# A change to a kernel

A Trainium2 kernel in Tile for eight cores. Each change is traced through the code before it is run; then its result is given, and at the end why.

## The inputs

From the reference program:

~~~python
kernel_name = 'mk_perceiver_d1_seqx_r8_f3d151'
~~~

The reference program's inputs, by name, type and shape, before any split over the cores:

~~~text
x: bfloat16 [32, 32, 256]
ctx_512: bfloat16 [32, 257, 64]
L0_xattn_Wq: bfloat16 [2048, 256]
L0_xattn_w_kc_q: bfloat16 [16, 128, 192]
L0_xattn_w_kc_kv: bfloat16 [16, 128, 64]
L0_xattn_W_qr: bfloat16 [16, 192, 64]
L0_xattn_W_kr: bfloat16 [16, 64, 64]
L0_xattn_Wo: bfloat16 [256, 2048]
L0_attn_wq_codes: bfloat16 [256, 2048]
L0_attn_wq_scales: bfloat16 [8, 2048]
L0_attn_bq: bfloat16 [2048]
L0_attn_wk_codes: bfloat16 [256, 2048]
L0_attn_wk_scales: bfloat16 [8, 2048]
L0_attn_bk: bfloat16 [2048]
L0_attn_wv_codes: bfloat16 [256, 2048]
L0_attn_wv_scales: bfloat16 [8, 2048]
L0_attn_bv: bfloat16 [2048]
L0_attn_wo_codes: bfloat16 [2048, 256]
L0_attn_wo_scales: bfloat16 [64, 256]
L0_attn_bo: bfloat16 [256]
L0_ffn_router_weight: bfloat16 [64, 256]
L0_ffn_gate_up_proj: bfloat16 [64, 256, 192]
L0_ffn_down_proj: bfloat16 [64, 96, 256]
~~~

## The kernel

This version passes the check below.

~~~python
import numpy as np
import concourse.bass as bass
from concourse import mybir
from concourse.kernels.custom_comms.mesh import tile_mesh_allgather_device
from concourse.masks import make_identity
BF = mybir.dt.bfloat16
F16 = mybir.dt.float16
F32 = mybir.dt.float32
ACT = mybir.ActivationFunctionType
OP = mybir.AluOpType
AX = mybir.AxisListType
ALL = ("core_a", "core_b", "hbm")
GROUPS = [list(range(8))]
def input_shard_spec():
    return {
        "x": (ALL, None, None),
        "ctx_512": (ALL, None, None),
        "L0_xattn_Wq": (ALL, None),
        "L0_xattn_w_kc_q": (ALL, None, None),
        "L0_xattn_w_kc_kv": (ALL, None, None),
        "L0_xattn_W_qr": (ALL, None, None),
        "L0_xattn_W_kr": (ALL, None, None),
        "L0_xattn_Wo": (None, ALL),
        "L0_attn_wq_codes": (None, ALL),
        "L0_attn_wq_scales": (None, ALL),
        "L0_attn_wk_codes": (None, ALL),
        "L0_attn_wk_scales": (None, ALL),
        "L0_attn_wv_codes": (None, ALL),
        "L0_attn_wv_scales": (None, ALL),
        "L0_attn_wo_codes": (ALL, None),
        "L0_attn_wo_scales": (ALL, None),
    }
def _dram(ap, offset, dims):
    base = ap[tuple(slice(None) for _ in ap.shape)]
    return bass.AP(base.tensor, offset, dims)
def _rope():
    dim, n = 64, 257
    inv = 1.0 / 10000.0 ** (np.arange(0, dim, 2, dtype=np.float32) / dim)
    fr = np.arange(n, dtype=np.float32)[:, None] * inv[None, :]
    sin = np.repeat(np.sin(fr), 2, axis=-1)
    cos = np.repeat(np.cos(fr), 2, axis=-1)
    sin[:, :32] *= -1.0
    return np.concatenate([cos, sin], axis=1).astype(np.float32)
def kernel(tc, ins, outs):
    nc = tc.nc
    out = outs[0]
    rope_d = nc.inline_tensor(_rope(), name="rope_tab")
    pre = np.zeros((8, 8), np.float32)
    for p in range(8):
        pre[p, :p] = 1.0 / 128.0
    pre_d = nc.inline_tensor(pre, name="pre_tab")
    E = mybir.EngineType
    with (
        tc.sbuf_pool(name="const", bufs=1) as cp,
        tc.sbuf_pool(name="wk", bufs=2) as wk,
        tc.psum_pool(name="ps", bufs=3) as ps,
        tc.manual_schedule(engines={E.PE, E.Activation, E.DVE}),
    ):
        turn = [0]
        def bank(k=None, dt=F32):
            if k is None:
                k = turn[0] % 7
                turn[0] += 1
            return ps.tile([128, 512 if dt == F32 else 1024], dt, name="bank", tag=f"bank{k}", bufs=1)
        accb = ps.tile([128, 512], F32, name="accb", tag="acc", bufs=1)
        def spin(n, bk=None):
            dst = accb[:, 256:512] if bk is None else bank(bk)[:, 0:256]
            for _ in range(n):
                nc.tensor.matmul(dst, lhsT=zz[:, 0:128], rhs=zz[:], start=True, stop=True)
        def spin_into(n, into):
            for _ in range(n):
                nc.tensor.matmul(into, lhsT=zz[:, 0:128], rhs=zz[:], start=False, stop=False)
        def split(hi, lo, src):
            nc.scalar.copy(out=hi, in_=src)
            nc.vector.tensor_tensor(out=lo, in0=src, in1=hi, op=OP.subtract)
        def gather(dst, src, stream):
            tile_mesh_allgather_device(tc, dst, src, "R p f -> S p R f", replica_groups=GROUPS, stream=stream)
        def load(dst, src):
            return nc.sync.dma_start(out=dst, in_=src)
        pid = nc.sync.partition_id()
        bz = cp.tile([128, 2304], BF, name="bz")
        zz = cp.tile([128, 256], BF, name="zz")
        nc.vector.memset(zz[:], 0.0)
        spin(10)
        nc.vector.memset(bz[:], 0.0)
        x_sb = cp.tile([128, 256], BF, name="x_sb")
        wq = cp.tile([128, 2, 256], BF, name="wq")
        wkq = cp.tile([128, 2, 192], BF, name="wkq")
        wkr = cp.tile([64, 2, 64], BF, name="wkr")
        wqr = cp.tile([96, 2, 2, 64], BF, name="wqr")
        nc.scalar.dma_start(out=wkq[:], in_=ins["L0_xattn_w_kc_q"][:, :, :].rearrange("h k q -> k h q"))
        nc.scalar.dma_start(out=x_sb[:], in_=ins["x"][:, :, :].flatten().rearrange("(p f) -> p f", p=128))
        half = cp.tile([128, 1], F32, name="half")
        nc.vector.memset(half[:], -0.5)
        dummy = cp.tile([128, 1], F32, name="dummy")
        nc.scalar.activation(out=dummy[:], in_=half[:], func=ACT.Exp)
        load(wqr[:], ins["L0_xattn_W_qr"][:, :, :].rearrange("h (c q) r -> q h c r", c=2))
        load(wkr[:], ins["L0_xattn_W_kr"][:, :, :].rearrange("h d r -> d h r"))
        load(wq[:], ins["L0_xattn_Wq"][:, :].rearrange("(h k) d -> k h d", h=2))
        ctx = ins["ctx_512"]
        kv = cp.tile([128, 4, 2, 64], BF, name="kv")
        for c in range(2):
            load(kv[:, :, c, :], ctx[:, 128 * c:128 * c + 128, :].rearrange("b p d -> p b d"))
        tab = cp.tile([128, 2, 128], F32, name="tab")
        load(tab[:], rope_d[0:256, :].rearrange("(c p) f -> p c f", c=2))
        wkv = cp.tile([128, 2, 64], BF, name="wkv")
        nc.scalar.dma_start(out=wkv[:], in_=ins["L0_xattn_w_kc_kv"][:, :, :].rearrange("h k d -> k h d"))
        wo = cp.tile([128, 2, 256], BF, name="wo")
        nc.scalar.dma_start(out=wo[:], in_=ins["L0_xattn_Wo"][:, :].rearrange("(c o) k -> o c k", c=2))
        kvx = cp.tile([128, 4, 64], BF, name="kvx")
        load(kvx[:], _dram(ctx, 256 * 64, [[0, 128], [257 * 64, 4], [1, 64]]))
        tabx = cp.tile([128, 128], F32, name="tabx")
        load(tabx[:], _dram(rope_d, 256 * 128, [[0, 128], [1, 128]]))
        cod = cp.tile([128, 4, 2, 256], BF, name="cod", tag="s9")
        scales = {}
        for i, n in enumerate("qkv"):
            load(cod[:, i], ins[f"L0_attn_w{n}_codes"][:, :].rearrange("(p c) f -> p c f", c=2))
            scales[n] = cp.tile([128, 256], BF, name=f"scales_{n}")
            load(scales[n][:], _dram(ins[f"L0_attn_w{n}_scales"], 0, [[256, 8], [0, 16], [1, 256]]))
        load(cod[:, 3], ins["L0_attn_wo_codes"][:, :].rearrange("(h k) f -> k h f", h=2))
        scales["o"] = cp.tile([128, 2, 256], BF, name="scales_o")
        for h in range(2):
            load(scales["o"][:, h, :], _dram(ins["L0_attn_wo_scales"], h * 4 * 256, [[256, 4], [0, 32], [1, 256]]))
        load(bz[0:1, 0:2048], ins["L0_attn_bq"][:].unsqueeze(0))
        load(bz[0:1, 2048:2304], ins["L0_attn_bo"][:].unsqueeze(0))
        bv = cp.tile([16, 128], BF, name="bv")
        load(bv[:], ins["L0_attn_bv"][:].rearrange("(h k) -> h k", h=16))
        rw = cp.tile([64, 256], BF, name="rw")
        load(rw[:], ins["L0_ffn_router_weight"][:, :])
        prem = cp.tile([128, 8], F32, name="prem")
        load(prem[:], pre_d[bass.ds(pid, 1), :].to_broadcast([128, 8]))
        idf = cp.tile([128, 128], F32, name="idf")
        make_identity(nc, idf[:])
        ones = cp.tile([128, 128], BF, name="ones")
        nc.vector.memset(ones[:], 1.0)
        e0 = cp.tile([128, 128], BF, name="e0")
        nc.vector.memset(e0[:], 0.0)
        nc.vector.memset(e0[0:1, :], 1.0)
        idb = cp.tile([128, 128], BF, name="idb")
        nc.vector.tensor_copy(out=idb[:], in_=idf[:])
        def norm_s(xin):
            st = wk.tile([128, 6], F32, name="bnst", tag="bnst")
            nc.vector.bn_stats(out=st[:], in_=xin)
            mv = wk.tile([128, 2], F32, name="bnmv", tag="bnmv")
            nc.vector.bn_aggr(out=mv[:], in_=st[:])
            rs = wk.tile([128, 1], F32, name="rstd", tag="rstd")
            nc.vector.tensor_scalar(out=mv[:, 1:2], in0=mv[:, 1:2], scalar1=1e-5, scalar2=None, op0=OP.add)
            op = nc.gpsimd.tensor_tensor(out=rs[:], in0=mv[:, 1:2], in1=half[:], op=OP.pow)
            return mv, rs, op
        def norm_x(xin, mv, rs):
            xn = wk.tile([128, 256], F32, name="xn", tag="xn", bufs=1)
            nc.vector.tensor_scalar(out=xn[:], in0=xin, scalar1=mv[:, 0:1], scalar2=rs[:], op0=OP.subtract, op1=OP.mult)
            return xn
        def norm_a(xin):
            mv, rs, _ = norm_s(xin)
            return norm_x(xin, mv, rs)
        def norm_b(xn, name, dt=BF, bk=5):
            pt = bank(bk)
            for c in range(2):
                nc.tensor.transpose(pt[:, 128 * c:128 * c + 128], xn[:, c:256:2], idf[:])
            hi = cp.tile([128, 2, 128], dt, name=name + "_hi")
            lo = cp.tile([128, 2, 128], BF, name=name + "_lo")
            split(hi[:].rearrange("p c t -> p (c t)"), lo[:].rearrange("p c t -> p (c t)"), pt[:, :256])
            return hi, lo
        mv1, rs1, pow1 = norm_s(x_sb[:])
        kdx = cp.tile([128, 4, 2, 64], F32, name="kdx", tag="s10")
        kcx = cp.tile([128, 4, 64], F32, name="kcx", tag="r1")
        rtx = cp.tile([128, 4, 64], F32, name="rtx", tag="r2")
        with tc.issue_after(pow1.ins):
            nc.gpsimd.tensor_tensor(out=kcx[:], in0=kvx[:], in1=tabx[:, 0:64].unsqueeze(1).to_broadcast([128, 4, 64]), op=OP.mult)
            for a, b in ((0, 32), (32, 0)):
                nc.gpsimd.tensor_tensor(out=rtx[:, :, a:a + 32], in0=kvx[:, :, b:b + 32], in1=tabx[:, 64 + a:96 + a].unsqueeze(1).to_broadcast([128, 4, 32]), op=OP.mult)
        kc = cp.tile([128, 4, 2, 64], F32, name="kc", tag="s7")
        rt = cp.tile([128, 4, 2, 64], F32, name="rt", tag="s8")
        kd = cp.tile([128, 4, 2, 2, 64], F32, name="kd", tag="s0")
        flat2 = lambda t: t.rearrange("p a b -> p (a b)")
        wrt = cp.tile([64, 512], BF, name="wrt")
        pk = bank(dt=BF)
        for h in range(2):
            for c in range(2):
                o = 96 * (2 * h + c)
                nc.tensor.transpose(pk[0:64, o:o + 96], wqr[:, h, c, :], idb[0:96, 0:96])
        for h in range(2):
            nc.tensor.transpose(pk[0:64, 384 + 64 * h:448 + 64 * h], wkr[:, h, :], idb[0:64, 0:64])
        nc.vector.tensor_copy(out=wrt[:], in_=pk[0:64, 0:512])
        xn1 = norm_x(x_sb[:], mv1, rs1)
        wkqt = cp.tile([96, 4, 128], BF, name="wkqt")
        pq_ = bank(dt=BF)
        for h in range(2):
            for c in range(2):
                o = 128 * (2 * h + c)
                nc.tensor.transpose(pq_[0:96, o:o + 128], wkq[:, h, 96 * c:96 * c + 96], idb[:])
        t1 = cp.tile([96, 2, 4, 64], BF, name="t1")
        p1 = bank()
        for h in range(2):
            for c in range(2):
                o = 64 * (2 * h + c)
                nc.tensor.matmul(p1[0:96, o:o + 64], lhsT=wrt[:, 96 * (2 * h + c):96 * (2 * h + c) + 96], rhs=wrt[:, 384 + 64 * h:448 + 64 * h], start=True, stop=True)
        nc.vector.tensor_copy(out=flat2(wkqt[:]), in_=pq_[0:96, 0:512])
        split(flat2(t1[:, 0]), flat2(t1[:, 1]), p1[0:96, 0:256])
        t2 = cp.tile([128, 2, 2, 64], BF, name="t2")
        p2_ = bank()
        for h in range(2):
            for k, (l, c) in enumerate(((0, 0), (0, 1), (1, 0), (1, 1))):
                nc.tensor.matmul(p2_[:, 64 * h:64 * h + 64], lhsT=wkqt[:, 2 * h + c, :], rhs=t1[:, l, 2 * h + c, :], start=(k == 0), stop=(k == 3))
        x1h, x1l = norm_b(xn1, "xa")
        nc.vector.tensor_tensor(out=kc[:], in0=kv[:], in1=tab[:, :, 0:64].unsqueeze(1).to_broadcast([128, 4, 2, 64]), op=OP.mult)
        split(flat2(t2[:, 0]), flat2(t2[:, 1]), p2_[:, 0:128])
        a_mine = cp.tile([128, 2, 2, 128], BF, name="a_mine")
        pa = bank()
        for c in range(2):
            for h in range(2):
                o = 128 * c + 64 * h
                for l in range(2):
                    nc.tensor.matmul(pa[:, o:o + 64], lhsT=wq[:, h, c:256:2], rhs=t2[:, l, h, :], start=(l == 0), stop=(l == 1))
        for a, b in ((0, 32), (32, 0)):
            nc.vector.tensor_tensor(out=rt[:, :, :, a:a + 32], in0=kv[:, :, :, b:b + 32], in1=tab[:, :, 64 + a:96 + a].unsqueeze(1).to_broadcast([128, 4, 2, 32]), op=OP.mult)
        split(flat2(a_mine[:, 0]), flat2(a_mine[:, 1]), pa[:, 0:256])
        def rope_add(b):
            nc.vector.tensor_tensor(out=kd[:, b], in0=kc[:, b].unsqueeze(2).to_broadcast([128, 2, 2, 64]), in1=rt[:, b].unsqueeze(2).to_broadcast([128, 2, 2, 64]), op=OP.add)
        wot = cp.tile([128, 2, 256], BF, name="wot")
        pw = bank(dt=BF)
        for h in range(2):
            for c in range(2):
                nc.tensor.transpose(pw[:, 256 * h + 128 * c:256 * h + 128 * c + 128], wo[:, c, 128 * h:128 * h + 128], idb[:])
        a_all = cp.tile([128, 8, 2, 2, 128], BF, name="a_all", tag="s3")
        gather(a_all[:].rearrange("p r l c m -> p r (l c m)"), a_mine[:].rearrange("p l c m -> p (l c m)"), "a")
        nc.scalar.copy(out=wot[:].rearrange("p h d -> p (h d)"), in_=pw[:, 0:512])
        for b in range(4):
            rope_add(b)
        kt_hi = cp.tile([128, 4, 258], BF, name="kt_hi")
        kt_lo = cp.tile([128, 4, 258], BF, name="kt_lo")
        ktp = []
        for bb in range(2):
            ktp.append(bank())
            for i in range(4):
                b, c = 2 * bb + i // 2, i % 2
                nc.tensor.transpose(ktp[bb][:, 128 * i:128 * i + 128], kd[:, b, c].rearrange("p r d -> p (r d)"), idf[:])
        b_mine = cp.tile([128, 2, 256], BF, name="b_mine")
        pb = bank()
        for h in range(2):
            nc.tensor.matmul(pb[64 * h:64 * h + 64, 0:256], lhsT=wkv[:, h, :], rhs=wot[:, h, :], start=True, stop=True)
        split(b_mine[:, 0], b_mine[:, 1], pb[:, 0:256])
        b_all = cp.tile([128, 8, 2, 256], BF, name="b_all", tag="s4")
        gather(b_all[:].rearrange("p r l m -> p r (l m)"), b_mine[:].rearrange("p l m -> p (l m)"), "b")
        trig = [i for i in nc.cur_bb.bb.instructions if "Trigger" in type(i).__name__][-1]
        w_mine = cp.tile([128, 4, 512], F16, name="w_mine", tag="s2")
        def dequant(i):
            n = "qkvo"[i]
            sc = scales[n][:] if n == "o" else scales[n][:].unsqueeze(1).to_broadcast([128, 2, 256])
            nc.vector.tensor_tensor(out=w_mine[:, i].rearrange("p (c f) -> p c f", c=2), in0=cod[:, i], in1=sc, op=OP.mult)
        nc.vector.tensor_tensor(out=kdx[:], in0=kcx[:].unsqueeze(2).to_broadcast([128, 4, 2, 64]), in1=rtx[:].unsqueeze(2).to_broadcast([128, 4, 2, 64]), op=OP.add)
        for bb in range(2):
            split(kt_hi[:, 2 * bb:2 * bb + 2, 0:256], kt_lo[:, 2 * bb:2 * bb + 2, 0:256], ktp[bb][:].rearrange("p (b k) -> p b k", b=2))
        px = bank()
        for b in range(4):
            nc.tensor.transpose(px[:, 2 * b:2 * b + 2], kdx[0:2, b].rearrange("p r d -> p (r d)"), idf[0:2, 0:2])
        split(kt_hi[:, :, 256:258], kt_lo[:, :, 256:258], px[:, 0:8].rearrange("p (b k) -> p b k", b=4))
        for i in range(4):
            dequant(i)
        spin(8)
        w_all = cp.tile([128, 8, 4, 2, 256], F16, name="w_all")
        gather(w_all[:].rearrange("p r l c m -> p r (l c m)"), w_mine[:].rearrange("p l m -> p (l m)"), "w")
        tri = cp.tile([128, 128], BF, name="tri")
        selm = cp.tile([128, 64, 32], BF, name="selm")
        selt = cp.tile([128, 8, 128], BF, name="selt")
        kv2 = cp.tile([128, 4, 2, 129], F16, name="kv2", tag="s9")
        kdx1 = cp.tile([128, 4, 65], F32, name="kdx1")
        with tc.issue_after(trig):
            nc.gpsimd.tensor_copy(out=kv2[:, :, :, 0:64], in_=kd[:, :, :, 0, :])
            nc.gpsimd.tensor_tensor(out=kv2[:, :, :, 65:129], in0=kd[:, :, :, 0, :], in1=kv2[:, :, :, 0:64], op=OP.subtract)
            nc.gpsimd.memset(kv2[:, :, :, 64:65], 1.0)
            nc.gpsimd.memset(kdx1[:, :, 64:65], 1.0)
            nc.gpsimd.tensor_copy(out=kdx1[:, :, 0:64], in_=kdx[:, :, 0, :])
            nc.gpsimd.memset(tri[:], 1.0)
            nc.gpsimd.affine_select(out=tri[:], in_=tri[:], compare_op=OP.is_gt, fill=0.0, base=0, pattern=[[1, 128]], channel_multiplier=-1)
            nc.gpsimd.tensor_copy(out=selm[:], in_=idb[:, 0:64].unsqueeze(2).to_broadcast([128, 64, 32]))
            nc.gpsimd.tensor_copy(out=selt[:], in_=prem[:].unsqueeze(2).to_broadcast([128, 8, 128]))
        qs = [cp.tile([128, 4, 8, 32], BF, name=f"qs{i}", tag=("s7", "s8")[i]) for i in range(2)]
        last = {}
        halves = [(slice(64 * s, 64 * s + 64), slice(64 - 64 * s, 128 - 64 * s)) for s in range(2)]
        pqs = {}
        def qa_mm(ph):
            for jj in range(2):
                pq = accb[:, 256 * jj:256 * jj + 256] if ph else bank(4 + jj)[:, 0:256]
                for j in range(2):
                    r = 4 * ph + 2 * jj + j
                    k = 0
                    for c in range(2):
                        for l, xx in ((0, x1h), (0, x1l), (1, x1h)):
                            last["qa"] = nc.tensor.matmul(pq[:, 128 * j:128 * j + 128], lhsT=a_all[:, r, l, c, :], rhs=xx[:, c, :], start=(k == 0), stop=(k == 5))
                            k += 1
                if ph == 0:
                    pqs[0, jj] = pq.rearrange("p (r b t) -> p b r t", r=2, b=4), slice(2 * jj, 2 * jj + 2)
            if ph == 1:
                pqs[1, 0] = accb[:].rearrange("p (r b t) -> p b r t", r=4, b=4), slice(4, 8)
        def qa_hi(ph):
            for jj in range(2 - ph):
                pqv, rs = pqs[ph, jj]
                for s, (hi, lo) in enumerate(halves):
                    nc.scalar.copy(out=qs[s][hi, :, rs, :], in_=pqv[hi])
        def qa_lo(ph):
            for s, (hi, lo) in enumerate(halves):
                for jj in range(2 - ph):
                    pqv, rs = pqs[ph, jj]
                    nc.vector.tensor_tensor(out=qs[s][lo, :, rs, :], in0=pqv[hi], in1=qs[s][hi, :, rs, :], op=OP.subtract)
        ct_hi = cp.tile([128, 8, 128], BF, name="ct_hi", tag="s5")
        ct_lo = cp.tile([128, 8, 128], BF, name="ct_lo", tag="s6")
        csb = cp.tile([128, 2, 4, 2, 64], F32, name="csb", tag="s1")
        st = [dict() for _ in range(8)]
        def s_mm(i):
            ph, b = divmod(i, 4)
            st[i]["sp"] = sp = [bank(2 * (i % 2) + s) for s in range(2)]
            for s in range(2):
                for k, kt in enumerate((kt_hi, kt_lo)):
                    nc.tensor.matmul(sp[s][:, 0:257], lhsT=qs[s][:, b, 4 * ph:4 * ph + 4, :].rearrange("p r t -> p (r t)"), rhs=kt[:, b, 0:257], start=(k == 0), stop=(k == 1))
        def s_max(i, mid=None):
            sp = st[i]["sp"]
            st[i]["nm"] = nm = wk.tile([128, 2], F32, name="nm", tag="nm", bufs=3)
            for s in range(2):
                nc.vector.tensor_reduce(out=nm[:, s:s + 1], in_=sp[s][:, 0:257], axis=AX.X, op=OP.max, negate=True)
                if s == 0 and mid is not None:
                    c_mul(mid)
        def s_exp(i, s):
            b, sp, nm = i % 4, st[i]["sp"], st[i]["nm"]
            if s == 0:
                st[i]["pp"] = wk.tile([128, 2, 258], F32, name="pp", tag="pp", bufs=3)
            pp = st[i]["pp"]
            nc.scalar.activation(out=pp[:, s, 0:257], in_=sp[s][:, 0:257], func=ACT.Exp, bias=nm[:, s:s + 1])
            if s == 1:
                st[i]["pr"] = pr = wk.tile([128, 2, 65], F32, name="pr", tag="pr", bufs=3)
                nc.gpsimd.tensor_tensor(out=pr[:], in0=kdx1[:, b:b + 1, :].to_broadcast([128, 2, 65]), in1=pp[:, :, 256:257].to_broadcast([128, 2, 65]), op=OP.mult)
        def t_mm(i):
            pp = st[i]["pp"]
            st[i]["tp"] = tp = bank(4 + i % 2)
            for s in range(2):
                for c in range(2):
                    nc.tensor.transpose(tp[:, 256 * s + 128 * c:256 * s + 128 * c + 128], pp[:, s, 128 * c:128 * c + 128], idf[:])
        def t_hi(i):
            st[i]["pth"] = pth = wk.tile([128, 4, 128], F16, name="pth", tag="pth", bufs=2)
            nc.scalar.copy(out=pth[:].rearrange("p c t -> p (c t)"), in_=st[i]["tp"][:, 0:512])
        def t_lo(i):
            st[i]["ptl"] = ptl = wk.tile([128, 4, 128], BF, name="ptl", tag="ptl", bufs=2)
            fl = lambda t: t[:].rearrange("p c t -> p (c t)")
            nc.vector.tensor_tensor(out=fl(ptl), in0=st[i]["tp"][:], in1=fl(st[i]["pth"]), op=OP.subtract)
        def pv_mm(i):
            b, pt = i % 4, (st[i]["pth"], st[i]["ptl"])
            st[i]["pc"] = pc = bank(6)
            for s in range(2):
                for k, (a, c, l) in enumerate(((0, 0, 0), (0, 0, 1), (0, 1, 1), (0, 1, 0), (1, 0, 0), (1, 1, 0))):
                    nc.tensor.matmul(pc[:, 65 * s:65 * s + 65 - l], lhsT=pt[a][:, 2 * s + c, :], rhs=kv2[:, b, c, 65 * l:65 + 64 * l], start=(k == 0), stop=(k == 5))
        def c_out(i):
            ph, b = divmod(i, 4)
            pcv = st[i]["pc"][:, 0:130].rearrange("p (s d) -> p s d", s=2)
            st[i]["cs"] = cs = wk.tile([128, 2, 65], F32, name="cs", tag="cs", bufs=3)
            nc.vector.tensor_tensor(out=cs[:], in0=pcv, in1=st[i]["pr"][:], op=OP.add)
        def c_mul(i):
            ph, b = divmod(i, 4)
            cs = st[i]["cs"]
            eng = nc.vector if i == 7 else nc.gpsimd
            rin = wk.tile([128, 2], F32, name="rin", tag="rin", bufs=3)
            nc.vector.reciprocal(out=rin[:], in_=cs[:, :, 64])
            eng.tensor_tensor(out=csb[:, ph, b], in0=cs[:, :, 0:64], in1=rin[:].unsqueeze(2).to_broadcast([128, 2, 64]), op=OP.mult)
        def ctr_mm(ph):
            st[ph]["pct"] = pct = bank(ph)
            for b in range(4):
                if ph == 1 and b == 3:
                    spin_into(3, po)
                nc.tensor.transpose(pct[:, 128 * b:128 * b + 128], csb[:, ph, b].rearrange("p s d -> p (s d)"), idf[:])
        def ctr_split(ph):
            dst = lambda t: t[:, 4 * ph:4 * ph + 4, :].rearrange("p l (b t) -> p b l t", b=4)
            split(dst(ct_hi), dst(ct_lo), st[ph]["pct"][:].rearrange("p (b l t) -> p b l t", b=4, l=4))
        po = accb[:, 0:256]
        def bo_mm(ph):
            if ph == 0:
                nc.tensor.matmul(po, lhsT=idb[:], rhs=x_sb[:], start=True, stop=False)
            mms = [(cc, r, l) for cc, l in ((ct_hi, 0), (ct_hi, 1), (ct_lo, 0)) for r in range(4 * ph, 4 * ph + 4)]
            for k, (cc, r, l) in enumerate(mms):
                nc.tensor.matmul(po, lhsT=cc[:, r, :], rhs=b_all[:, r, l, :], start=False, stop=(ph == 1 and k == 11))
        gu = cp.tile([128, 2, 2, 64, 96], BF, name="gu")
        wd = cp.tile([128, 16, 3, 256], BF, name="wd")
        gud = ins["L0_ffn_gate_up_proj"][:, :, :].rearrange("e (p c) (i f) -> c i p e f", c=2, i=2)
        dnd = ins["L0_ffn_down_proj"][:, :, :].rearrange("e i o -> (e i) o").rearrange("(g p j) o -> p g j o", p=128, j=3)
        qa_mm(0)
        qa_hi(0)
        qa_lo(0)
        qa_mm(1)
        s_mm(0)
        qa_hi(1)
        s_max(0)
        s_exp(0, 0)
        s_exp(0, 1)
        s_mm(1)
        s_max(1)
        qa_lo(1)
        prev = []
        for g in range(4):
            ld = [load(gu[:, c, i, 16 * g:16 * g + 16], gud[c, i, :, 16 * g:16 * g + 16]) for c in range(2) for i in range(2)]
            ld.append(load(wd[:, 4 * g:4 * g + 4], dnd[:, 4 * g:4 * g + 4]))
            for l in ld:
                src = last["qa"] if len(prev) < 2 else prev[-2]
                tc.add_manual_dep(l.ins, src.ins.name, mybir.DependencyInfo(mybir.DependencyClass.Sync, mybir.DependencyReason.DATA), reason="order")
                prev.append(l)
        for i in range(8):
            t_mm(i)
            if i < 6:
                s_mm(i + 2)
            if i >= 1:
                if i < 7:
                    s_max(i + 1, i - 3 if i >= 3 else None)
                t_lo(i - 1)
                pv_mm(i - 1)
                if i < 7:
                    s_exp(i + 1, 0)
                t_hi(i)
                if i < 7:
                    s_exp(i + 1, 1)
            else:
                s_exp(1, 0)
                t_hi(0)
                s_exp(1, 1)
            if i >= 2:
                c_out(i - 2)
            if i == 7:
                c_mul(4)
                c_mul(5)
                ctr_mm(0)
        t_lo(7)
        pv_mm(7)
        c_out(6)
        ctr_split(0)
        c_out(7)
        c_mul(6)
        c_mul(7)
        bo_mm(0)
        ctr_mm(1)
        spin_into(3, po)
        ctr_split(1)
        bo_mm(1)
        xr1 = cp.tile([128, 256], F32, name="xr1", tag="r1")
        mv2, rs2, _ = norm_s(po)
        nc.scalar.copy(out=xr1[:], in_=po)
        bvt = cp.tile([128, 16], BF, name="bvt")
        pbv = bank(dt=BF)
        nc.tensor.transpose(pbv[:, 0:16], bv[:], idb[0:16, 0:16])
        nc.scalar.copy(out=bvt[:], in_=pbv[:, 0:16])
        rwt = cp.tile([128, 2, 64], BF, name="rwt")
        pr = bank(dt=BF)
        for c in range(2):
            nc.tensor.transpose(pr[:, 64 * c:64 * c + 64], rw[:, c:256:2], idb[0:64, 0:64])
        nc.scalar.copy(out=rwt[:].rearrange("p c e -> p (c e)"), in_=pr[:, 0:128])
        def bvo(h0, h1):
            if h0 == 0:
                nc.tensor.matmul(po, lhsT=e0[:], rhs=bz[:, 2048:2304], start=True, stop=False)
            for h in range(h0, h1):
                nc.tensor.matmul(po, lhsT=bvt[:, h:h + 1].to_broadcast([128, 128]), rhs=w_all[:, h // 2, 3, h % 2, :], start=False, stop=False)
        spin(5, 0)
        bvo(0, 6)
        xn2 = norm_x(xr1[:], mv2, rs2)
        x2h, x2l = norm_b(xn2, "xb", F16)
        bvo(6, 9)
        xrs = cp.tile([128, 2, 256], BF, name="xrs")
        nc.gpsimd.tensor_copy(out=xrs[:, 0], in_=xr1[:])
        nc.gpsimd.tensor_tensor(out=xrs[:, 1], in0=xr1[:], in1=xrs[:, 0], op=OP.subtract)
        qh = [cp.tile([128, 16, 128], BF, name=f"qh{i}", tag=("s0", "s1")[i]) for i in range(2)]
        kh = [cp.tile([128, 16, 128], BF, name=f"kh{i}", tag=("s2", "s9")[i]) for i in range(2)]
        pqk = {}
        part = lambda t, q: t[:, 4 * q:4 * q + 4]
        def qk(q, wi, bk):
            pqk[q, wi] = pq = bank(bk)
            terms = [[(w_all[:, h // 2, wi, c, 128 * (h % 2):128 * (h % 2) + 128], xx[:, c, :]) for xx in (x2h, x2l) for c in range(2)] for h in range(4 * q, 4 * q + 4)]
            if wi == 0:
                for j in range(4):
                    terms[j].insert(0, (bz[:, 128 * (4 * q + j):128 * (4 * q + j) + 128], e0[:]))
            n = len(terms[0])
            order = [(j, i) for j in range(4) for i in range(n)]
            if (q, wi) == (0, 0):
                order = [(j, i) for i0, i1 in ((0, 1), (1, 3), (3, 5)) for j in range(4) for i in range(i0, i1)]
            for k, (j, i) in enumerate(order):
                l, rr = terms[j][i]
                nc.tensor.matmul(pq[:, 128 * j:128 * j + 128], lhsT=l, rhs=rr, start=(k == 0), stop=(k == len(order) - 1))
            nc.scalar.copy(out=part((qh, kh)[wi][0], q).rearrange("p h t -> p (h t)"), in_=pq[:])
        def qk_lo(q, wi):
            dst = (qh, kh)[wi]
            fl = lambda t: part(t, q).rearrange("p h t -> p (h t)")
            nc.vector.tensor_tensor(out=fl(dst[1]), in0=pqk[q, wi][:], in1=fl(dst[0]), op=OP.subtract)
        sst = {}
        nm2 = cp.tile([128, 16], F32, name="nm2")
        sm2 = cp.tile([128, 16], F32, name="sm2")
        p2 = cp.tile([128, 16, 32], F32, name="p2", tag="s7")
        p2u = cp.tile([128, 16, 32], F32, name="p2u", tag="s8")
        p2hl = cp.tile([128, 2, 16, 32], BF, name="p2hl", tag="s10")
        p2h, p2l = p2hl[:, 0], p2hl[:, 1]
        bc = lambda t, q: part(t, q).unsqueeze(2).to_broadcast([128, 4, 32])
        def scores(q, bk):
            sst[q] = bank(bk)
            for h in range(4):
                for i, (a, b_) in enumerate(((0, 0), (1, 0), (0, 1))):
                    for b in range(4):
                        nc.tensor.matmul(sst[q][32 * b:32 * b + 32, 32 * h:32 * h + 32], lhsT=qh[a][:, 4 * q + h, 32 * b:32 * b + 32], rhs=kh[b_][:, 4 * q + h, 32 * b:32 * b + 32], start=(i == 0), stop=(i == 2), tile_position=(0, 32 * b))
        sv = lambda q: sst[q][:, 0:128].rearrange("p (h k) -> p h k", h=4)
        def sm_a(q):
            sm_a1(q)
            sm_a2(q)
        def sm_a1(q):
            s3 = sv(q)
            nc.vector.tensor_reduce(out=part(nm2, q), in_=s3, axis=AX.X, op=OP.max)
        def sm_a2(q):
            nc.vector.tensor_tensor(out=part(p2, q), in0=sv(q), in1=bc(nm2, q), op=OP.subtract)
        def sm_e(q):
            nc.scalar.activation(out=part(p2, q), in_=part(p2, q), func=ACT.Exp, scale=float(128.0 ** -0.5))
        def sm_b(q):
            sm_b1(q)
            sm_b2(q)
            sm_b3(q)
        def sm_b1(q):
            nc.vector.tensor_reduce(out=part(sm2, q), in_=part(p2, q), axis=AX.X, op=OP.add)
            nc.vector.reciprocal(out=part(sm2, q), in_=part(sm2, q))
        def sm_b2(q):
            nc.vector.tensor_tensor(out=part(p2, q), in0=part(p2, q), in1=bc(sm2, q), op=OP.mult)
        def sm_b3(q):
            nc.vector.transpose(out=part(p2u, q).rearrange("p h q -> p (h q)"), in_=part(p2, q).rearrange("p h q -> p (h q)"))
        def sm_d(q):
            nc.scalar.copy(out=part(p2h, q), in_=part(p2u, q))
            nc.gpsimd.tensor_tensor(out=part(p2l, q), in0=part(p2u, q), in1=part(p2h, q), op=OP.subtract)
        vt = cp.tile([128, 2, 2048], BF, name="vt", tag="s3")
        vh, vl = vt[:, 0], vt[:, 1]
        pvb = {}
        def vproj(vv, bk):
            pvb[vv] = pvv = bank(bk)
            for j in range(2):
                for k, (xx, c) in enumerate(((x2h, 0), (x2h, 1), (x2l, 0), (x2l, 1))):
                    nc.tensor.matmul(pvv[:, 256 * j:256 * j + 256], lhsT=xx[:, c, :], rhs=w_all[:, 2 * vv + j, 2, c, :], start=(k == 0), stop=(k == 3))
            nc.scalar.copy(out=vh[:, 512 * vv:512 * vv + 512], in_=pvv[:])
        def v_lo(vv):
            sl = slice(512 * vv, 512 * vv + 512)
            nc.vector.tensor_tensor(out=vl[:, sl], in0=pvb[vv][:], in1=vh[:, sl], op=OP.subtract)
        ot = cp.tile([128, 2, 16, 128], BF, name="ot", tag="s4")
        oh, ol = ot[:, 0], ot[:, 1]
        pob = {}
        def pv2(h0, h1, bks, base=None):
            if bks:
                pob[h0] = [bank(k) for k in bks]
            base = h0 if base is None else base
            for h in range(h0, h1):
                for i, (v, p) in enumerate(((vh, p2h), (vl, p2h), (vh, p2l))):
                    for b in range(4):
                        nc.tensor.matmul(pob[base][b][:, 32 * (h - base):32 * (h - base) + 32], lhsT=v[32 * b:32 * b + 32, 128 * h:128 * h + 128], rhs=p[32 * b:32 * b + 32, h, :], start=(i == 0), stop=(i == 2), tile_position=(32 * b, 0))
        def o_hi(h0, h1, b):
            nc.scalar.copy(out=oh[:, h0:h1, 32 * b:32 * b + 32], in_=pob[h0][b][:, 0:32 * (h1 - h0)].rearrange("p (h q) -> p h q", q=32))
        def o_lo(h0, h1, b):
            sl = lambda t: t[:, h0:h1, 32 * b:32 * b + 32]
            nc.vector.tensor_tensor(out=sl(ol), in0=pob[h0][b][:, 0:32 * (h1 - h0)].rearrange("p (h q) -> p h q", q=32), in1=sl(oh), op=OP.subtract)
        def oproj(h0, h1, lo):
            o = (oh, ol)[lo]
            for h in range(h0, h1):
                nc.tensor.matmul(po, lhsT=o[:, h, :], rhs=w_all[:, h // 2, 3, h % 2, :], start=False, stop=(h == 15 and lo == 1))
        qk(0, 0, 0)
        qk_lo(0, 0)
        qk(0, 1, 1)
        qk_lo(0, 1)
        qk(1, 0, 2)
        qk_lo(1, 0)
        scores(0, 5)
        sm_a(0)
        qk(1, 1, 3)
        qk_lo(1, 1)
        sm_e(0)
        sm_b(0)
        qk(2, 0, 0)
        qk_lo(2, 0)
        scores(1, 6)
        sm_a(1)
        qk(2, 1, 1)
        qk_lo(2, 1)
        sm_e(1)
        sm_d(0)
        sm_b(1)
        qk(3, 0, 2)
        qk_lo(3, 0)
        scores(2, 5)
        sm_a(2)
        qk(3, 1, 3)
        qk_lo(3, 1)
        sm_e(2)
        vproj(0, 4)
        sm_d(1)
        sm_b1(2)
        v_lo(0)
        bvo(9, 12)
        scores(3, 6)
        sm_a1(3)
        sm_b2(2)
        sm_a2(3)
        sm_b3(2)
        sm_e(3)
        vproj(1, 0)
        sm_d(2)
        sm_b1(3)
        v_lo(1)
        sm_b2(3)
        sm_b3(3)
        pv2(0, 4, (5, 3, 2, 1))
        vproj(2, 4)
        pv2(4, 8, None, 0)
        for b in range(4):
            o_hi(0, 8, b)
            o_lo(0, 8, b)
            if b == 1:
                v_lo(2)
        sm_d(3)
        vproj(3, 0)
        v_lo(3)
        for i in range(2):
            nc.tensor.matmul(po, lhsT=idb[:], rhs=xrs[:, i], start=False, stop=False)
        oproj(0, 8, 0)
        bvo(12, 16)
        pv2(8, 12, (6, 4, 5, 3))
        for b in range(4):
            o_hi(8, 12, b)
            o_lo(8, 12, b)
        oproj(0, 8, 1)
        pv2(12, 16, (2, 1, 0, 6))
        for b in range(4):
            o_hi(12, 16, b)
            o_lo(12, 16, b)
        oproj(8, 12, 0)
        oproj(8, 12, 1)
        oproj(12, 16, 0)
        oproj(12, 16, 1)
        nc.scalar.activation(out=dummy[:], in_=half[:], func=ACT.Silu)
        xr2 = cp.tile([128, 256], F32, name="xr2", tag="r2")
        mv3, rs3, _ = norm_s(po)
        nc.scalar.copy(out=xr2[:], in_=po)
        xn3 = norm_x(xr2[:], mv3, rs3)
        spin(9, 0)
        x3h, x3l = norm_b(xn3, "xc")
        hub = [cp.tile([128, 10, 384], BF, name="hub0", tag="s3"), cp.tile([128, 6, 384], BF, name="hub1", tag="s4")]
        hu = lambda g: hub[g // 10][:, g % 10, :]
        def gate_up(g):
            gate_mm(g)
            hu_mul(g)
        pus = {}
        def gate_mm(g):
            pg, pu_ = bank(2 * (g % 3)), bank(2 * (g % 3) + 1)
            for i in range(2):
                for j in range(3):
                    for c in range(2):
                        nc.tensor.matmul((pg, pu_)[i][:, 128 * j:128 * j + 128], lhsT=gu[:, c, i, 4 * g:4 * g + 4, :].rearrange("p e f -> p (e f)")[:, j:384:3], rhs=x3h[:, c, :], start=(c == 0), stop=(c == 1))
            pus[g] = pu_, (sg := wk.tile([128, 384], BF, name="sg", tag="sg", bufs=3))
            nc.scalar.activation(out=sg[:], in_=pg[:, 0:384], func=ACT.Silu)
        def hu_mul(g):
            nc.vector.tensor_tensor(out=hu(g), in0=pus[g][0][:, 0:384], in1=pus[g][1][:], op=OP.mult)
        gate_mm(0)
        pl = bank(6)
        for i in range(4):
            nc.tensor.matmul(pl[:, 0:64], lhsT=(x3h, x3l)[i // 2][:, i % 2, :], rhs=rwt[:, i % 2, :], start=(i == 0), stop=(i == 3))
        lg = cp.tile([128, 64], F32, name="lg")
        nc.vector.tensor_copy(out=lg[:], in_=pl[:, 0:64])
        m8 = cp.tile([128, 8], F32, name="m8")
        nc.vector.max(out=m8[:], in_=lg[:])
        mask = cp.tile([128, 64], BF, name="mask")
        nc.vector.tensor_scalar(out=mask[:], in0=lg[:], scalar1=m8[:, 7:8], scalar2=None, op0=OP.is_ge)
        nm8 = cp.tile([128, 1], F32, name="nm8")
        nc.vector.tensor_scalar(out=nm8[:], in0=m8[:, 0:1], scalar1=-0.5, scalar2=None, op0=OP.mult)
        hu_mul(0)
        gate_up(1)
        th = cp.tile([128, 64], F32, name="th")
        nc.scalar.activation(out=th[:], in_=lg[:], func=ACT.Tanh, bias=nm8[:], scale=0.5)
        ex = cp.tile([128, 64], F32, name="ex")
        nc.vector.tensor_scalar(out=ex[:], in0=th[:], scalar1=-1.0, scalar2=1.0, op0=OP.mult, op1=OP.add)
        nc.vector.reciprocal(out=ex[:], in_=ex[:])
        nc.vector.scalar_tensor_tensor(out=ex[:], in0=th[:], scalar=1.0, in1=ex[:], op0=OP.add, op1=OP.mult)
        gate_up(2)
        pcn = bank(6)
        nc.tensor.matmul(pcn[:, 0:64], lhsT=ones[:], rhs=mask[:], start=True, stop=True)
        cnt = cp.tile([128, 64], BF, name="cnt")
        nc.vector.tensor_copy(out=cnt[:], in_=pcn[:, 0:64])
        cnt_all = cp.tile([128, 8, 64], BF, name="cnt_all")
        gather(cnt_all[:], cnt[:], "c")
        wm = cp.tile([128, 64], F32, name="wm")
        wsum = cp.tile([128, 1], F32, name="wsum")
        nc.vector.scalar_tensor_tensor(out=wm[:], in0=ex[:], scalar=1.0, in1=mask[:], op0=OP.mult, op1=OP.mult, accum_out=wsum[:])
        nc.vector.reciprocal(out=wsum[:], in_=wsum[:])
        nc.vector.tensor_scalar(out=wm[:], in0=wm[:], scalar1=wsum[:], scalar2=None, op0=OP.mult)
        NPRE = 10
        for g in range(3, NPRE):
            gate_up(g)
        pcs = bank(6)
        nc.tensor.matmul(pcs[:, 0:64], lhsT=tri[:], rhs=mask[:], start=True, stop=False)
        for r in range(8):
            nc.tensor.matmul(pcs[:, 0:64], lhsT=selt[:, r, :], rhs=cnt_all[:, r, :], start=False, stop=(r == 7))
        wf = cp.tile([128, 2, 64], BF, name="wf")
        for i in range(2):
            nc.vector.scalar_tensor_tensor(out=wf[:, i], in0=pcs[:, 0:64], scalar=127.5, in1=wm[:], op0=OP.is_lt, op1=OP.mult)
        gate_up(NPRE)
        pwt = bank(6, dt=BF)
        nc.tensor.transpose(pwt[:, 0:128], wf[:].rearrange("p i e -> p (i e)"), idb[:])
        wt = cp.tile([128, 128], BF, name="wt")
        nc.vector.tensor_copy(out=wt[:], in_=pwt[:, 0:128])
        wbc = cp.tile([128, 16, 128], BF, name="wbc", tag="s1")
        py = accb[:, 0:128]
        def wsel(q):
            pbc = bank(6)
            for j in range(4):
                g = 4 * q + j
                nc.tensor.matmul(pbc[:, 128 * j:128 * j + 128], lhsT=selm[:, 4 * g:4 * g + 4, :].rearrange("p e m -> p (e m)"), rhs=wt[:], start=True, stop=True)
            nc.scalar.copy(out=wbc[:, 4 * q:4 * q + 4].rearrange("p g t -> p (g t)"), in_=pbc[:])
        def hmul(g):
            h3 = hu(g).rearrange("p (j t) -> p j t", j=3)
            nc.vector.tensor_tensor(out=h3, in0=h3, in1=wbc[:, g:g + 1, :].to_broadcast([128, 3, 128]), op=OP.mult)
        def down(g, dst, c):
            for j in range(3):
                nc.tensor.matmul(dst, lhsT=hu(g)[:, 128 * j:128 * j + 128], rhs=wd[:, g, j, 128 * c:128 * c + 128], start=(g == 0 and j == 0), stop=(g == 15 and j == 2))
        nh = nd = 0
        for k, g in enumerate(range(NPRE + 1, 16)):
            gate_up(g)
            if k < 4:
                wsel(k)
            for _ in range(3):
                if nh < min(4 * (k + 1), 16):
                    hmul(nh)
                    nh += 1
            while k > 0 and nd < nh - 3:
                down(nd, py, 0)
                nd += 1
        while nh < 16:
            hmul(nh)
            nh += 1
        y_mine = cp.tile([128, 2, 128], BF, name="y_mine")
        y_all = cp.tile([128, 8, 2, 128], BF, name="y_all", tag="s0")
        od = out[:, :, :].rearrange("(r b) s d -> (b s) r d", r=8)
        py1 = bank(2)[:, 0:128]
        n1 = 0
        while nd < 16:
            if n1 < 3:
                down(n1, py1, 1)
                n1 += 1
            down(nd, py, 0)
            nd += 1
        for g in range(n1, 16):
            down(g, py1, 1)
        for c, p in enumerate((py, py1)):
            nc.vector.tensor_tensor(out=y_mine[:, c], in0=p, in1=xr2[:, 128 * c:128 * c + 128], op=OP.add)
            gather(y_all[:, :, c, :], y_mine[:, c], f"y{c}")
        nc.sync.dma_start(out=od, in_=y_all[:].rearrange("p r c d -> p r (c d)"))
~~~

## The check

Each version is built for the chip and then run in the instruction-level simulator with its race detector on. The run must end, and the outputs must be finite and agree with the reference within bounds. A version can fail by a data race, a semaphore race, a deadlock, NaN or inf, wrong values, a read of memory that it has not written, or a refusal by the build. The simulator fills memory that was never written with NaN and refuses most reads of bytes that still belong to an earlier tile. Tile gives a tile its slot at its first write; tiles of one tag take their slots in the order in which the code first writes them, while other ready work may be reordered; a deadlock over slots is found when the kernel is built. The race detector takes semaphore waits and drains, with what follows from them, as order. Queue order serves between TensorE's matmuls and transposes, except in the row-tile case below; on another engine it does not order a compute instruction's write after an earlier compute instruction's read, whatever the distance. It also counts as data races, when nothing orders them, two engines on one PSUM bank and 32-partition quadrant, reads included; two matmuls from different row tiles of one tiling mode into one bank and quadrant; and two Pool instructions in which different Q7 cores both read or both write the same 16 partitions, the cores being counted from each operand's start partition. A wait on an engine's compute instruction covers its earlier compute instructions. Most reads of SBUF or PSUM bytes last written under another tensor's name are refused, padding included.

## Change 1, to the kernel above

~~~diff
--- before.py
+++ after.py
@@ -78,11 +78,9 @@
         def load(dst, src):
             return nc.sync.dma_start(out=dst, in_=src)
         pid = nc.sync.partition_id()
-        bz = cp.tile([128, 2304], BF, name="bz")
         zz = cp.tile([128, 256], BF, name="zz")
         nc.vector.memset(zz[:], 0.0)
         spin(10)
-        nc.vector.memset(bz[:], 0.0)
         x_sb = cp.tile([128, 256], BF, name="x_sb")
         wq = cp.tile([128, 2, 256], BF, name="wq")
         wkq = cp.tile([128, 2, 192], BF, name="wkq")
@@ -121,6 +119,8 @@
         scales["o"] = cp.tile([128, 2, 256], BF, name="scales_o")
         for h in range(2):
             load(scales["o"][:, h, :], _dram(ins["L0_attn_wo_scales"], h * 4 * 256, [[256, 4], [0, 32], [1, 256]]))
+        bz = cp.tile([128, 2304], BF, name="bz")
+        nc.gpsimd.memset(bz[:], 0.0)
         load(bz[0:1, 0:2048], ins["L0_attn_bq"][:].unsqueeze(0))
         load(bz[0:1, 2048:2304], ins["L0_attn_bo"][:].unsqueeze(0))
         bv = cp.tile([16, 128], BF, name="bv")
@@ -162,18 +162,15 @@
             lo = cp.tile([128, 2, 128], BF, name=name + "_lo")
             split(hi[:].rearrange("p c t -> p (c t)"), lo[:].rearrange("p c t -> p (c t)"), pt[:, :256])
             return hi, lo
-        mv1, rs1, pow1 = norm_s(x_sb[:])
         kdx = cp.tile([128, 4, 2, 64], F32, name="kdx", tag="s10")
         kcx = cp.tile([128, 4, 64], F32, name="kcx", tag="r1")
         rtx = cp.tile([128, 4, 64], F32, name="rtx", tag="r2")
-        with tc.issue_after(pow1.ins):
-            nc.gpsimd.tensor_tensor(out=kcx[:], in0=kvx[:], in1=tabx[:, 0:64].unsqueeze(1).to_broadcast([128, 4, 64]), op=OP.mult)
-            for a, b in ((0, 32), (32, 0)):
-                nc.gpsimd.tensor_tensor(out=rtx[:, :, a:a + 32], in0=kvx[:, :, b:b + 32], in1=tabx[:, 64 + a:96 + a].unsqueeze(1).to_broadcast([128, 4, 32]), op=OP.mult)
         kc = cp.tile([128, 4, 2, 64], F32, name="kc", tag="s7")
         rt = cp.tile([128, 4, 2, 64], F32, name="rt", tag="s8")
         kd = cp.tile([128, 4, 2, 2, 64], F32, name="kd", tag="s0")
         flat2 = lambda t: t.rearrange("p a b -> p (a b)")
+        def rope_add(b):
+            nc.vector.tensor_tensor(out=kd[:, b], in0=kc[:, b].unsqueeze(2).to_broadcast([128, 2, 2, 64]), in1=rt[:, b].unsqueeze(2).to_broadcast([128, 2, 2, 64]), op=OP.add)
         wrt = cp.tile([64, 512], BF, name="wrt")
         pk = bank(dt=BF)
         for h in range(2):
@@ -183,29 +180,33 @@
         for h in range(2):
             nc.tensor.transpose(pk[0:64, 384 + 64 * h:448 + 64 * h], wkr[:, h, :], idb[0:64, 0:64])
         nc.vector.tensor_copy(out=wrt[:], in_=pk[0:64, 0:512])
-        xn1 = norm_x(x_sb[:], mv1, rs1)
         wkqt = cp.tile([96, 4, 128], BF, name="wkqt")
         pq_ = bank(dt=BF)
         for h in range(2):
             for c in range(2):
                 o = 128 * (2 * h + c)
                 nc.tensor.transpose(pq_[0:96, o:o + 128], wkq[:, h, 96 * c:96 * c + 96], idb[:])
+        nc.scalar.copy(out=flat2(wkqt[:]), in_=pq_[0:96, 0:512])
+        mv1, rs1, pow1 = norm_s(x_sb[:])
+        with tc.issue_after(pow1.ins):
+            nc.gpsimd.tensor_tensor(out=kcx[:], in0=kvx[:], in1=tabx[:, 0:64].unsqueeze(1).to_broadcast([128, 4, 64]), op=OP.mult)
+            for a, b in ((0, 32), (32, 0)):
+                nc.gpsimd.tensor_tensor(out=rtx[:, :, a:a + 32], in0=kvx[:, :, b:b + 32], in1=tabx[:, 64 + a:96 + a].unsqueeze(1).to_broadcast([128, 4, 32]), op=OP.mult)
         t1 = cp.tile([96, 2, 4, 64], BF, name="t1")
         p1 = bank()
         for h in range(2):
             for c in range(2):
                 o = 64 * (2 * h + c)
                 nc.tensor.matmul(p1[0:96, o:o + 64], lhsT=wrt[:, 96 * (2 * h + c):96 * (2 * h + c) + 96], rhs=wrt[:, 384 + 64 * h:448 + 64 * h], start=True, stop=True)
-        nc.vector.tensor_copy(out=flat2(wkqt[:]), in_=pq_[0:96, 0:512])
         split(flat2(t1[:, 0]), flat2(t1[:, 1]), p1[0:96, 0:256])
         t2 = cp.tile([128, 2, 2, 64], BF, name="t2")
         p2_ = bank()
         for h in range(2):
             for k, (l, c) in enumerate(((0, 0), (0, 1), (1, 0), (1, 1))):
                 nc.tensor.matmul(p2_[:, 64 * h:64 * h + 64], lhsT=wkqt[:, 2 * h + c, :], rhs=t1[:, l, 2 * h + c, :], start=(k == 0), stop=(k == 3))
-        x1h, x1l = norm_b(xn1, "xa")
+        xn1 = norm_x(x_sb[:], mv1, rs1)
+        split(flat2(t2[:, 0]), flat2(t2[:, 1]), p2_[:, 0:128])
         nc.vector.tensor_tensor(out=kc[:], in0=kv[:], in1=tab[:, :, 0:64].unsqueeze(1).to_broadcast([128, 4, 2, 64]), op=OP.mult)
-        split(flat2(t2[:, 0]), flat2(t2[:, 1]), p2_[:, 0:128])
         a_mine = cp.tile([128, 2, 2, 128], BF, name="a_mine")
         pa = bank()
         for c in range(2):
@@ -213,29 +214,30 @@
                 o = 128 * c + 64 * h
                 for l in range(2):
                     nc.tensor.matmul(pa[:, o:o + 64], lhsT=wq[:, h, c:256:2], rhs=t2[:, l, h, :], start=(l == 0), stop=(l == 1))
-        for a, b in ((0, 32), (32, 0)):
-            nc.vector.tensor_tensor(out=rt[:, :, :, a:a + 32], in0=kv[:, :, :, b:b + 32], in1=tab[:, :, 64 + a:96 + a].unsqueeze(1).to_broadcast([128, 4, 2, 32]), op=OP.mult)
+        a, b = 0, 32
+        nc.vector.tensor_tensor(out=rt[:, :, :, a:a + 32], in0=kv[:, :, :, b:b + 32], in1=tab[:, :, 64 + a:96 + a].unsqueeze(1).to_broadcast([128, 4, 2, 32]), op=OP.mult)
         split(flat2(a_mine[:, 0]), flat2(a_mine[:, 1]), pa[:, 0:256])
-        def rope_add(b):
-            nc.vector.tensor_tensor(out=kd[:, b], in0=kc[:, b].unsqueeze(2).to_broadcast([128, 2, 2, 64]), in1=rt[:, b].unsqueeze(2).to_broadcast([128, 2, 2, 64]), op=OP.add)
+        a_all = cp.tile([128, 8, 2, 2, 128], BF, name="a_all", tag="s3")
+        gather(a_all[:].rearrange("p r l c m -> p r (l c m)"), a_mine[:].rearrange("p l c m -> p (l c m)"), "a")
+        a, b = 32, 0
+        nc.vector.tensor_tensor(out=rt[:, :, :, a:a + 32], in0=kv[:, :, :, b:b + 32], in1=tab[:, :, 64 + a:96 + a].unsqueeze(1).to_broadcast([128, 4, 2, 32]), op=OP.mult)
+        kt_hi = cp.tile([128, 4, 258], BF, name="kt_hi")
+        kt_lo = cp.tile([128, 4, 258], BF, name="kt_lo")
+        def kt_half(bb):
+            ktp = bank()
+            for i in range(4):
+                b, c = 2 * bb + i // 2, i % 2
+                nc.tensor.transpose(ktp[:, 128 * i:128 * i + 128], kd[:, b, c].rearrange("p r d -> p (r d)"), idf[:])
+            split(kt_hi[:, 2 * bb:2 * bb + 2, 0:256], kt_lo[:, 2 * bb:2 * bb + 2, 0:256], ktp[:].rearrange("p (b k) -> p b k", b=2))
         wot = cp.tile([128, 2, 256], BF, name="wot")
         pw = bank(dt=BF)
         for h in range(2):
             for c in range(2):
                 nc.tensor.transpose(pw[:, 256 * h + 128 * c:256 * h + 128 * c + 128], wo[:, c, 128 * h:128 * h + 128], idb[:])
-        a_all = cp.tile([128, 8, 2, 2, 128], BF, name="a_all", tag="s3")
-        gather(a_all[:].rearrange("p r l c m -> p r (l c m)"), a_mine[:].rearrange("p l c m -> p (l c m)"), "a")
+        x1h, x1l = norm_b(xn1, "xa")
         nc.scalar.copy(out=wot[:].rearrange("p h d -> p (h d)"), in_=pw[:, 0:512])
         for b in range(4):
             rope_add(b)
-        kt_hi = cp.tile([128, 4, 258], BF, name="kt_hi")
-        kt_lo = cp.tile([128, 4, 258], BF, name="kt_lo")
-        ktp = []
-        for bb in range(2):
-            ktp.append(bank())
-            for i in range(4):
-                b, c = 2 * bb + i // 2, i % 2
-                nc.tensor.transpose(ktp[bb][:, 128 * i:128 * i + 128], kd[:, b, c].rearrange("p r d -> p (r d)"), idf[:])
         b_mine = cp.tile([128, 2, 256], BF, name="b_mine")
         pb = bank()
         for h in range(2):
@@ -244,23 +246,22 @@
         b_all = cp.tile([128, 8, 2, 256], BF, name="b_all", tag="s4")
         gather(b_all[:].rearrange("p r l m -> p r (l m)"), b_mine[:].rearrange("p l m -> p (l m)"), "b")
         trig = [i for i in nc.cur_bb.bb.instructions if "Trigger" in type(i).__name__][-1]
+        kt_half(0)
+        kt_half(1)
+        nc.vector.tensor_tensor(out=kdx[:], in0=kcx[:].unsqueeze(2).to_broadcast([128, 4, 2, 64]), in1=rtx[:].unsqueeze(2).to_broadcast([128, 4, 2, 64]), op=OP.add)
+        px = bank()
+        for b in range(4):
+            nc.tensor.transpose(px[:, 2 * b:2 * b + 2], kdx[0:2, b].rearrange("p r d -> p (r d)"), idf[0:2, 0:2])
+        split(kt_hi[:, :, 256:258], kt_lo[:, :, 256:258], px[:, 0:8].rearrange("p (b k) -> p b k", b=4))
         w_mine = cp.tile([128, 4, 512], F16, name="w_mine", tag="s2")
         def dequant(i):
             n = "qkvo"[i]
             sc = scales[n][:] if n == "o" else scales[n][:].unsqueeze(1).to_broadcast([128, 2, 256])
             nc.vector.tensor_tensor(out=w_mine[:, i].rearrange("p (c f) -> p c f", c=2), in0=cod[:, i], in1=sc, op=OP.mult)
-        nc.vector.tensor_tensor(out=kdx[:], in0=kcx[:].unsqueeze(2).to_broadcast([128, 4, 2, 64]), in1=rtx[:].unsqueeze(2).to_broadcast([128, 4, 2, 64]), op=OP.add)
-        for bb in range(2):
-            split(kt_hi[:, 2 * bb:2 * bb + 2, 0:256], kt_lo[:, 2 * bb:2 * bb + 2, 0:256], ktp[bb][:].rearrange("p (b k) -> p b k", b=2))
-        px = bank()
-        for b in range(4):
-            nc.tensor.transpose(px[:, 2 * b:2 * b + 2], kdx[0:2, b].rearrange("p r d -> p (r d)"), idf[0:2, 0:2])
-        split(kt_hi[:, :, 256:258], kt_lo[:, :, 256:258], px[:, 0:8].rearrange("p (b k) -> p b k", b=4))
-        for i in range(4):
-            dequant(i)
-        spin(8)
+        dequant(0)
+        dequant(1)
+        spin(7)
         w_all = cp.tile([128, 8, 4, 2, 256], F16, name="w_all")
-        gather(w_all[:].rearrange("p r l c m -> p r (l c m)"), w_mine[:].rearrange("p l m -> p (l m)"), "w")
         tri = cp.tile([128, 128], BF, name="tri")
         selm = cp.tile([128, 64, 32], BF, name="selm")
         selt = cp.tile([128, 8, 128], BF, name="selt")
@@ -393,6 +394,9 @@
         s_mm(1)
         s_max(1)
         qa_lo(1)
+        dequant(2)
+        dequant(3)
+        gather(w_all[:].rearrange("p r l c m -> p r (l c m)"), w_mine[:].rearrange("p l m -> p (l m)"), "w")
         prev = []
         for g in range(4):
             ld = [load(gu[:, c, i, 16 * g:16 * g + 16], gud[c, i, :, 16 * g:16 * g + 16]) for c in range(2) for i in range(2)]
~~~

### Trace

**Step 1. The diff, hunk by hunk.**
- Hunk 1: drops the early `bz` tile and its DVE memset.
- Hunk 2: creates `bz` later, zeroes it with `nc.gpsimd.memset`, before the two loads into row 0.
- Hunk 3: moves `norm_s(x_sb)` and the Pool products for `kcx`/`rtx` (tags r1, r2) below the `pq_` transposes; moves `rope_add` up.
- Hunk 4: the `wkqt` copy goes from DVE to ACT; `xn1` is computed after the `p2_` matmuls; `norm_b(xn1, "xa")`, on bank 5, leaves this place; the `t2` split precedes `kc`.
- Hunk 5: the `rt` halves (tag s8) straddle the "a" gather; `ktp` becomes `kt_half`; `pw` is taken, transposed into, then `norm_b` runs, then `wot` is copied out of `pw`.
- Hunk 6: `kt_half(0)`, `kt_half(1)`, `kdx` and `px` come after the "b" gather; only `dequant(0)` and `dequant(1)` remain here; `spin(7)` replaces `spin(8)`.
- Hunk 7: `dequant(2)`, `dequant(3)` and the "w" gather come after `qa_lo(1)`.

**Step 2. `bz`.** Does every byte have a writer before its readers? `nc.gpsimd.memset(bz[:], 0.0)` covers all 128 by 2304 elements in SBUF, which GpSimd may write. The loads overwrite row 0 and follow by a tracked write-after-write dependency. First reader is `bvo(0, 6)`, through `bz[:, 2048:2304]`. No earlier line names `bz`. Closed.

**Step 3. `wkqt` on ACT.** `nc.scalar.copy(out=flat2(wkqt[:]), in_=pq_[0:96, 0:512])` reads bf16 PSUM and writes bf16 SBUF. The Trainium skill's PSUM page lets ScalarE read PSUM in any dtype at an element-aligned address. `pq_` comes before it on PE, and `p2_`, which reads `wkqt`, after. Legal and ordered.

**Step 4. Rotating banks.** `bank()` uses `turn[0] % 7`, and `spin(10)` uses `accb`, so the turn starts at 0. New trips: `pk` 0, `pq_` 1, `p1` 2, `p2_` 3, `pa` 4, `pw` 5, `pb` 6, the two `ktp` 0 and 1, `px` 2. The turn stands at 11 afterwards in both versions, so `pbv` still gets tag bank4 (11 % 7).

That corrects nothing upstream, but it shows one coincidence: `norm_b(..., bk=5)` calls `bank(bk)` with 5, and `pw` is on 5 too. Every bank tag has `bufs=1`.

**Step 5. Bank 5 before the change.** The old text ran `x1h, x1l = norm_b(xn1, "xa")` first. Its transposes and split finished with `pt` before `pw` was first written. `pw` on bank 5 then waited only for work ahead of it on ACT and DVE.

**Step 6. Bank 5 after the change.** The lines, in order:
- `pw = bank(dt=BF)`, four `nc.tensor.transpose(pw[...])`;
- `x1h, x1l = norm_b(xn1, "xa")`: `pt = bank(5)`, two transposes into `pt`, then `split`, which is `nc.scalar.copy(out=hi, in_=src)` and a DVE subtract, both reading `pt`;
- `nc.scalar.copy(out=wot[:]..., in_=pw[:, 0:512])`.

Can `pt` receive its slot? Bank 5's single slot belongs to `pw` from its first transpose. It is released once all accessors of `pw` are done, and the `wot` copy is one of them. So `pt`'s first PE transpose waits for the `wot` copy on ACT.

Can the `wot` copy go ahead? On ACT the `hi` copy of `x1h` stands in front of it, and that copy reads `pt`, so it needs the `pt` transposes. The ring is: `pt` transposes wait for `wot` copy; `wot` copy stands behind `hi` copy; `hi` copy waits for `pt` transposes.

**Step 7. Is there a way out of the ring?** Could ACT take the `wot` copy first? It is ready as soon as `pw` is filled, so a free scheduler could. The kernel opens `tc.manual_schedule(engines={E.PE, E.Activation, E.DVE})`, and Activation is named there, which reads as holding that engine to the written order. The body of that call is not printed. Could `pt` fall on another bank? `bk=5` is the default and the call passes none. Could `pw` be another tile number? Between `pk` and `pw`, only `pq_`, `p1`, `p2_` and `pa` advance the turn, so `pw` is 5. Could both live in one bank? Each is a full 2 KiB tile: 512 F32 or 1024 BF. No printed line breaks the ring.

**Step 8. `cod` and `kv2` on s9.** `kv2` needs `cod` released, and `cod` is now read last by `dequant(3)`, after `qa_lo(1)`. Does DVE before that point wait for Pool work behind `kv2`? `s_max(0)`, `s_max(1)`, `qa_lo(0)` and `qa_lo(1)` wait only on PE and ACT results. ACT's `s_exp(0, ...)` reads `sp` and `nm`; `pr` is Pool's own output, first read by `c_out(0)`, much later. The first `kv2` reader is `pv_mm(0)`, also after `dequant(3)`. No second ring here.

**Step 9. "w" gather and `w_mine`.** All four slices, 0 and 1 early, 2 and 3 late, are written before the moved `gather(...)`. `w_all` is first read in `bvo`. The `trig` taken for `issue_after` is the last trigger traced at that point, that of "b", as before. Values are complete.

**Step 10. `rt`, `kt`, `kdx`.** Both `rt` halves, (0, 32) and (32, 0), are written before `rope_add(0)`. `kd` is full before `kt_half(0)`; each `kt_half` splits its own bank, 0 then 1, whose former tiles `pk` and `pq_` were read out earlier. `kdx` is written on DVE before the `px` transposes, and `kcx`, `rtx` have their Pool writers earlier. `spin(7)` only rewrites scratch columns 256 to 511 of `accb` before `qa_mm(1)` starts afresh there. Nothing wrong in these.

**Step 11. Weighing.** One fault stands: a slot cycle on tag `bank5` between `pw` and the `xa` tile `pt`, closed by ACT's written order of `hi` copy before `wot` copy. It does not depend on timing. It would be met while slots are allotted, before any value, race or memory check. The doubt left is whether the unprinted body of `manual_schedule` truly pins Activation. The forecast is a deadlock found at build.

Verdict before the run: it deadlocks (chance of passing: 5 in 100).

### Result

The version deadlocked.

~~~text
concourse.bass_interp.DeadlockException: Deadlock detected!
Tile bank_268 (needed by I-269, InstMatmult from kernel.py::160) is waiting for a slot of tag 'bank5' of pool 'ps' (bufs=1); all of that tag's slots are held by bank_263.
If the tiles on a line above must be live at the same time, raise bufs= for their tag or give some of them another tag.
Core 0, ins I-270, InstMatmult from kernel.py::160 deadlocked waiting for instruction I-269, InstMatmult from kernel.py::160 to start in instruction I-270
Core 0, ins I-273, InstTensorCopy from kernel.py::74 deadlocked waiting for instruction I-269, InstMatmult from kernel.py::160 to complete in instruction I-273
Core 0, ins I-273, InstTensorCopy from kernel.py::74 deadlocked waiting for instruction I-270, InstMatmult from kernel.py::160 to complete in instruction I-273
Core 0, ins I-274, InstTensorTensor from kernel.py::75 deadlocked waiting for instruction I-269, InstMatmult from kernel.py::160 to complete in instruction I-274
Core 0, ins I-274, InstTensorTensor from kernel.py::75 deadlocked waiting for instruction I-273, InstTensorCopy from kernel.py::74 to complete in instruction I-274
Core 0, ins I-274, InstTensorTensor from kernel.py::75 deadlocked waiting for instruction I-270, InstMatmult from kernel.py::160 to complete in instruction I-274
Core 0, ins I-275, InstTensorCopy from kernel.py::238 deadlocked waiting for instruction I-273, InstTensorCopy from kernel.py::74 to start in instruction I-275
Core 0, ins I-276, InstTensorTensor from kernel.py::173 deadlocked waiting for instruction I-274, InstTensorTensor from kernel.py::75 to start in instruction I-276
Core 0, ins I-277, InstTensorTensor from kernel.py::173 deadlocked waiting for instruction I-276, InstTensorTensor from kernel.py::173 to start in instruction I-277
Core 0, ins I-278, InstTensorTensor from kernel.py::173 deadlocked waiting for instruction I-277, 
~~~

## Trying a fix

Step 6 found it: `bank_268` is `pt`, `bank_263` is `pw`. I-269 and I-270 are its transposes, I-273 the `hi` copy, and I-275, line 238, the `wot` copy held behind I-273. The repair must read `pw` out first; swapping the two statements keeps both banks and the moves.

~~~diff
--- before.py
+++ after.py
@@ -235,6 +235,6 @@
             for c in range(2):
                 nc.tensor.transpose(pw[:, 256 * h + 128 * c:256 * h + 128 * c + 128], wo[:, c, 128 * h:128 * h + 128], idb[:])
+        nc.scalar.copy(out=wot[:].rearrange("p h d -> p (h d)"), in_=pw[:, 0:512])
         x1h, x1l = norm_b(xn1, "xa")
-        nc.scalar.copy(out=wot[:].rearrange("p h d -> p (h d)"), in_=pw[:, 0:512])
         for b in range(4):
             rope_add(b)
~~~

The `wot` copy now needs only the `pw` transposes, which precede it on PE, so bank 5 is released before `pt` asks for it. No tile, tag or byte is added, and `pb` still follows both. The remaining risk is a fault hidden behind the build failure, most likely around `kv2` waiting on s9 for the late `dequant(3)`; steps 8 and 9 find no ring there. A pass is likely. Chance of passing: 88 in 100.

The patched version passed the check.

The pass confirms that reading `pw` out before `pt` asks for its slot removes the deadlock; it proves no other hunk alone, and the patched version was not run on a chip.

It cures the fault. It gives up only the `hi` copy ahead of the `wot` copy. "The repair must read `pw` out first" is too strong: the `norm_b` call could stand before the `pw` transposes. "needs only the `pw` transposes" omits earlier Activation work.

## Why change 1 failed

A tile keeps its slot until its last accessor is done. On an engine held to the written order, the access that frees a slot must not stand behind one that needs that slot. The order comes from `manual_schedule`, which names Activation.

In the passing kernel the same `bk=5` stood, but `norm_b` was written before `pw` was first filled, so its tile was finished with first.

On a chip. The build stops while the instructions are being ordered, so no program exists and nothing reaches a chip.

The trace in hindsight. The forecast was right that the version deadlocks. Step 6 decided it, and its ring is the one printed.

Step 4 is false in "The turn stands at 11 afterwards": `pk`, `pq_`, `p1`, `p2_`, `pa`, `pw`, `pb`, two `ktp` and `px` make 10 calls, so `pbv` gets `bank3` (10 % 7), not bank4. The error does not touch the finding.

Step 8 is false in "The first `kv2` reader is `pv_mm(0)`": the Pool subtract reads `kv2[:, :, :, 0:64]` earlier, inside the `issue_after(trig)` block.

Step 7 left open whether `manual_schedule` pins Activation; I-275 waiting for I-273 "to start" settles it.

To carry over. When a block that takes a fixed PSUM tag with `bufs=1` is moved between the fill and the read-out of a tile from a rotating allocator, count the rotation to see whether both land on one tag. If they do, check whether the engine's written order puts the newcomer's read before the read that frees the slot.
